# A change to a kernel

A Trainium2 kernel in raw Bass. Each change is traced through the code before it is run; then its result is given, and at the end why.

## The inputs

From the reference program:

~~~python
kernel_name = 'mk_seq_postln_d1_jaxref_r4_c45933'
_drawn_inputs = setup_inputs
def setup_inputs(seed: int=0):
    np.random.seed(seed)
    _w = jnp.asarray
    def _L0_attn_setup():
        import jax, jax.numpy as jnp
        import numpy as np
        K_FACTOR = 0.5
        key = jax.random.key(seed)
        k1, k2, k3, k4 = jax.random.split(key, 4)
        B, S, H, I = (1, 512, 1024, 2752)
        x = jax.random.normal(k1, (B, S, H), dtype=jnp.float32)
        w_gate = jax.random.normal(k2, (I, H), dtype=jnp.float32) * 0.02
        w_up = jax.random.normal(k3, (I, H), dtype=jnp.float32) * 0.02
        w_down = jax.random.normal(k4, (H, I), dtype=jnp.float32) * 0.02
        return {'x': x, 'w_gate': w_gate, 'w_up': w_up, 'w_down': w_down}
    _L0_attn_in = _L0_attn_setup()
    def _L0_ffn_setup():
        import jax, jax.numpy as jnp
        import numpy as np
        LORA_SCALING = 1.0 / 2.0
        def _qlora_linear(x, wq, A, B):
            w = jnp.tile(wq, (1, 4))
            base = x @ w.T
            lora = x @ A.T @ B.T
            return base + lora * LORA_SCALING
        key = jax.random.key(seed)
        ks = jax.random.split(key, 10)
        d, h, r = (1024, 2752, 2)
        return {'x': jax.random.normal(ks[0], (16, 1, d), dtype=jnp.float32), 'w1q': jax.random.normal(ks[1], (h, d // 4), dtype=jnp.float32) * 0.02, 'a1': jax.random.normal(ks[2], (r, d), dtype=jnp.float32) * 0.02, 'b1': jax.random.normal(ks[3], (h, r), dtype=jnp.float32) * 0.02, 'w3q': jax.random.normal(ks[4], (h, d // 4), dtype=jnp.float32) * 0.02, 'a3': jax.random.normal(ks[5], (r, d), dtype=jnp.float32) * 0.02, 'b3': jax.random.normal(ks[6], (h, r), dtype=jnp.float32) * 0.02, 'w2q': jax.random.normal(ks[7], (d, h // 4), dtype=jnp.float32) * 0.02, 'a2': jax.random.normal(ks[8], (r, h), dtype=jnp.float32) * 0.02, 'b2': jax.random.normal(ks[9], (d, r), dtype=jnp.float32) * 0.02}
    _L0_ffn_in = _L0_ffn_setup()
    _d = {'L0_attn_x': _L0_attn_in['x'], 'L0_attn_w_gate': _L0_attn_in['w_gate'], 'L0_attn_w_up': _L0_attn_in['w_up'], 'L0_attn_w_down': _L0_attn_in['w_down'], 'L0_ffn_w1q': _L0_ffn_in['w1q'], 'L0_ffn_a1': _L0_ffn_in['a1'], 'L0_ffn_b1': _L0_ffn_in['b1'], 'L0_ffn_w3q': _L0_ffn_in['w3q'], 'L0_ffn_a3': _L0_ffn_in['a3'], 'L0_ffn_b3': _L0_ffn_in['b3'], 'L0_ffn_w2q': _L0_ffn_in['w2q'], 'L0_ffn_a2': _L0_ffn_in['a2'], 'L0_ffn_b2': _L0_ffn_in['b2']}
    _x0 = _d['L0_attn_x']
    _d['L0_attn_x'] = jax.random.normal(jax.random.fold_in(jax.random.key(seed), 1), (2, 1024, 1024), dtype=_x0.dtype)
    del _x0
    return _d
def setup_inputs(seed=0):
    import zlib
    import numpy as np
    out = dict(_drawn_inputs(seed))
    spreads = {}
    factors = {'L0_ffn_a1': 8.0,
     'L0_ffn_b1': 8.0,
     'L0_ffn_a3': 8.0,
     'L0_ffn_b3': 8.0,
     'L0_ffn_a2': 8.0,
     'L0_ffn_b2': 8.0}
    for name, (base, spread) in spreads.items():
        noise = np.random.default_rng([zlib.crc32(name.encode()), seed]).standard_normal(out[name].shape)
        drawn = base * np.exp(spread * noise) if base else spread * noise
        out[name] = jnp.asarray(drawn.astype(out[name].dtype))
    for name, factor in factors.items():
        out[name] = (out[name] * factor).astype(out[name].dtype)
    return out
~~~

## The kernel

This version passes the check below. Parts that the changes do not touch are left out, as marked.

~~~python
from contextlib import ExitStack
import concourse.bass as bass
from concourse import mybir
F32 = mybir.dt.float32
F32R = mybir.dt.float32r
I8 = mybir.dt.int8
I32 = mybir.dt.int32
ALU = mybir.AluOpType
ACT = mybir.ActivationFunctionType
AX = mybir.AxisListType
P = 128
TOK, H, I = 2048, 1024, 2752
TB = 512
NB = TOK // TB
NT = TB // P
KH = H // P
CW = 512
WIDTHS = (CW, CW, CW, CW, 384, 320)
NJ = len(WIDTHS)
FIRST = [sum(WIDTHS[:j]) for j in range(NJ)]
assert sum(WIDTHS) == I
EW = 344
KEEP_FROM = I // 2
NC = -(-I // P)
TAIL = I - (NC - 1) * P
SQ = 32
GROUPS = P // SQ
RING = 5
SETS = [list(range(FIRST[j] // P, -(-(FIRST[j] + WIDTHS[j]) // P))) for j in range(NJ)]
ROUNDS = 6
BIG = 1.0e30
EPS = 1e-5
NG = NJ * KH
# ... lines 34 to 41 stand in the diff
KQ = HQ // P
IQ = I // Q4
CQ = -(-IQ // P)
LASTQ = IQ - (CQ - 1) * P
HALF = P // 2
PAIR = HALF + LASTQ
R = 2
LORA = 0.5
STEPS = (CQ - 1) * Q4 + Q4 // 2
IB = (CQ - 1) * Q4 * P + Q4 // 2 * PAIR
LR = 96
NW2 = 2 * CQ
UP = 32
QUAD = (0, UP, 2 * UP, 3 * UP)
# ... lines 56 to 61 stand in the diff
    return 0 if b == 0 else 2 * NG + (2 * NG + ND) * (b - 1)
def up_at(b):
    return NG if b == 0 else gate_at(b) + NG + ND
def down_at(b):
    return gate_at(b + 1) + (NG if b < NB - 1 else 0)
LAST_D = down_at(NB - 1)
USED2 = LAST_D + ND
def rows_of(c):
    return P if c < CQ - 1 else PAIR
def steps_of(c):
    return Q4 if c < CQ - 1 else Q4 // 2
def number(h, p, bb):
# ... lines 74 to 79 left out
class Steps:
    def __init__(self, eng, sem):
        self.eng, self.sem, self.base, self.n, self.outer = eng, sem, 0, 0, []
    def mark(self, ins):
        ins.then_inc(self.sem, 1)
# ... lines 85 to 88 left out
    def done_apart(self, passed):
        self.done()
        self.eng.sem_inc(passed, 1)
# ... lines 92 to 98 left out
def program(nc, xT, xtok, wg, wu, wd, w13, w2, a13, a2, b1, b3, b2, out):
    x1 = nc.dram_tensor("x1", (NB, P, NT, H), F32, kind="Internal").ap()
    with ExitStack() as ctx:
        def sem(name):
            return ctx.enter_context(nc.semaphore(name))
        room = 212600
        arena = ctx.enter_context(nc.sbuf_tensor("arena", [P, room], I8))
        start = nc.sbuf_base - room if nc.sbuf_base >= room else 0
        at = {"next": start}
        def sb(name, shape, dt, size, offset=None):
            n = size
            for d in shape[1:]:
                n *= d
            o = at["next"] if offset is None else offset
            if offset is None:
                at["next"] = -(-(o + n) // 32) * 32
                assert at["next"] <= start + room, (name, at["next"] - start)
# ... lines 116 to 125 stand in the diff
        xTl = sb("xTl", [P, KH, TB], F32R, 4)
        wh = sb("wh", [P, RING * CW], F32R, 4)
        wl = sb("wl", [P, RING * CW], F32R, 4)
        x_in_place = sb("x_in_place", [P, KH, TB], F32, 4, offset=at["xTl"])
        w_in_place = sb("w_in_place", [P, RING * CW], F32, 4, offset=at["wl"])
        sgn = sb("sgn", [P, NT, I], I8, 1)
        junkd = sb("junkd", [P, I], I8, 1)
        junka = sb("junka", [P, I // 2], I8, 1)
        ident = sb("ident", [P, P], F32, 4)
        y = sb("y", [P, NT, H], F32, 4, offset=at["hTh"] + YC * TB * 4)
        scr = sb("scr", [P, I // 2], F32, 4)
        mags = sb("mags", [P, NT, NJ], F32, 4)
# ... lines 138 to 161 left out
        def put(name, shape, dt):
# ... lines 163 to 167 left out
            return sb(name, shape, dt, 4, offset=o)
# ... lines 169 to 175 left out
        assert over["at"] <= at["hTh"]
        over["at"] = at["xTh"]
        w2l = put("w2l", [P, CQ, H], F32R)
        w2_in_place = sb("w2_in_place", [P, CQ, H], F32, 4, offset=at["w2l"])
        xa = put("xa", [P, 2, H], F32)
        assert over["at"] <= at["wh"]
        over["at"] = at["hTh"]
        xsh = put("xsh", [P, 2, KQ, TB], F32R)
        xsl = put("xsl", [P, 2, KQ, TB], F32R)
        lx = put("lx", [P, 2, TB], F32R)
        acc = put("acc", [P, 2, R, TB], F32)
        assert over["at"] <= at["y"]
        over["at"] = at["hTl"]
        hq0h = put("hq0h", [P, CQ, TB], F32R)
        hq0l = put("hq0l", [P, CQ, TB], F32R)
        hq1h = put("hq1h", [P, CQ, TB], F32R)
        w13l = put("w13l", [P, 2, 2, 512], F32R)
        assert over["at"] <= at["xTh"]
        over["at"] = at["wh"]
        hq1l = put("hq1l", [P, CQ, TB], F32R)
# ... lines 196 to 198 left out
        fold = (sb("fold0", [P, CQ, TB], F32, 4, offset=at["hq0l"]), sb("fold1", [P, CQ, TB], F32, 4, offset=at["hq1l"]))
        w13_in_place = sb("w13_in_place", [P, 2, 2, 512], F32, 4, offset=at["w13l"])
        ya = (sb("ya0", [P, 2, H], F32, 4, offset=at["w13l"]), sb("ya1", [P, 2, H], F32, 4, offset=at["w13h"]))
# ... lines 202 to 206 left out
        sg = put("sg", [P, 2, TB], F32)
        h2 = put("h2", [P, 2, TB], F32)
# ... lines 209 to 212 left out
        t2s = put("t2s", [P, TB], F32R)
        rest = put("rest", [P, TB], F32)
        sel = put("sel", [P, R, LR], F32)
        assert over["at"] <= at["mags"]
        halves = sb("halves", [P, KH // 2, P], F32, 4, offset=at["rest"])
        b2raw = sb("b2raw", [P, H], F32, 4, offset=at["t2s"])
        def down_done(name, h):
            c = (at[name] - at[h]) // (TB * 4)
            assert c <= YC
            return LAST_D + 2 * (NC - c)
# ... lines 223 to 232 left out
        hi_done, lo_done, pe_used = sem("hi_done"), sem("lo_done"), sem("pe_used")
# ... lines 234 to 236 left out
        squares_done, t_hi, t_lo = sem("squares_done"), sem("t_hi"), sem("t_lo")
        t_in = [sem(f"t_in{i}") for i in range(2)]
# ... lines 239 to 254 left out
            sem("qh_done"), sem("ql_done"), sem("e_done"), sem("e_evac"), sem("out_done"))
        y_in = [sem(f"y_in{i}") for i in range(2)]
        passed_dve, passed_pool, passed_pe, passed_sp = (
            sem("passed_dve"), sem("passed_pool"), sem("passed_pe"), sem("passed_sp"))
        exact_s = sem("exact_s")
        consts, dve_s, act_s, pool_s = sem("consts"), sem("dve_s"), sem("act_s"), sem("pool_s")
        block = ctx.enter_context(nc.Block())
        FRONT, BACK = slice(0, NT - 1), slice(NT - 1, NT)
        def ring(n, cols=CW):
            return slice(n % RING * CW, n % RING * CW + cols)
        def in_chunk(j, t):
            o = NT * FIRST[j] + t * width(j)
# ... lines 267 to 272 stand in the diff
                if n >= RING:
                    sp.wait_ge(pe_used, n - RING + 1)
                sp.sem_inc(passed_sp, 1)
                sp.dma_start(w_in_place[:, ring(n, cols)], src).then_inc(raw_in[n % RING], 16)
            def load_gu(w, base, i):
                load(base + i, w[i, :, 0:width(i // KH)], width(i // KH))
            def load_x(b, k):
                if b:
# ... lines 281 to 306 stand in the diff
                    if b and i < KH - 3:
                        load_x(b, i + 3)
# ... lines 309 to 324 stand in the diff
            load_up(0)
            for b in range(1, NB):
# ... lines 327 to 334 stand in the diff
            def load_w2(d):
                rows = rows_of(d // 2)
# ... lines 337 to 343 stand in the diff
                sp.wait_ge(b_zero, 2)
                for i, src in ((0, b1), (1, b3)):
                    r0 = UP * (2 * half + i) + R * g
                    sp.dma_start(braw[r0:r0 + R, :], src).then_inc(b_in, 16)
                r0 = 32 * g + R * half
                sp.dma_start(b2raw[r0:r0 + R, :], b2).then_inc(b_in, 16)
            def load_xa(b, t):
                sp.wait_ge(x1_out, 16 * NT * (b + 1))
                i = NT * b + t
                if i >= 2:
                    sp.sem_inc(passed_sp, 1)
                    sp.wait_ge(x1t_done, i - 1)
                sp.sem_inc(passed_sp, 1)
                sp.dma_start(xa[:, i % 2, :], x1[b, :, t, :]).then_inc(xa_in[i % 2], 16)
            def load_13(h, p):
                n = PAIRS * h + p
# ... lines 360 to 366 stand in the diff
                for w in range(2):
                    sp.sem_inc(passed_sp, 1)
                    sp.dma_start(w13_in_place[:, n % 2, w, :], w13[p, w, :, :]).then_inc(w13_in[n % 2][w], 16)
            def load_y(b):
                if b % 2 == 0:
                    sp.wait_ge(w13_used, PAIRS * (b // 2 + 1))
                    sp.sem_inc(passed_sp, 1)
                    for i in range(2):
                        sp.dma_start(ya[i][:, :, :], x1[b, :, 2 * i:2 * i + 2, :]).then_inc(y_in[0], 16)
                else:
                    if b == 1:
                        sp.wait_ge(x1_out, 16 * NT * NB)
                    else:
                        sp.wait_ge(out_done, 16 * NT * (b - 1))
                    sp.sem_inc(passed_sp, 1)
# ... lines 382 to 402 stand in the diff
            for i in range(2, 2 * NT):
                load_xa(i // NT, i % NT)
            for h in range(2):
                for p in range(2, PAIRS):
                    load_13(h, p)
                    if p == PAIRS - 2:
                        load_y(2 * h + 1)
                if h == 0:
                    load_xa(2, 0)
                    load_xa(2, 1)
                load_y(2 * h)
                if h == 0:
                    for i in range(2, 2 * NT):
                        load_xa(2 + i // NT, i % NT)
                    for p in range(2):
                        load_13(1, p)
            sp.wait_ge(out_done, 16 * NT * NB)
        @block.gpsimd
        def _(pool):
# ... lines 422 to 429 left out
            def less(hi, lo, landed, done):
                nc.gpsimd.tensor_tensor(lo, landed, hi.bitcast(F32), ALU.subtract).then_inc(done, 1)
            def low(n, hi, lo, landed):
                pool.wait_ge(hi_done, n + 1)
                less(hi, lo, landed, lo_done)
            def low_gu(base, i):
                s = ring(base + i, width(i // KH))
                low(base + i, wh[:, s], wl[:, s], w_in_place[:, s])
# ... lines 438 to 440 left out
            def low_d(b, d):
                n = down_at(b) + d
                s = ring(n)
                if D_ORDER[d // 2] < NC - 1:
                    low(n, wh[:, s], wl[:, s], w_in_place[:, s])
                else:
                    pool.wait_ge(lo_done, n)
                    low(n, wh[TAIL:P, s], wh[TAIL:P, s], w_in_place[TAIL:P, s])
# ... lines 449 to 453 left out
            def low_gate(b):
                for i in range(NG):
# ... lines 456 to 460 left out
            def inv_std(n, whole=slice(0, NT)):
# ... lines 462 to 464 left out
            for i in range(NG):
# ... lines 466 to 469 left out
            for b in range(1, NB):
# ... lines 471 to 473 left out
                for i in range(NG):
# ... lines 475 to 477 left out
            for d in range(ND):
                low_d(NB - 1, d)
                if d >= ND - NW2:
                    e = d - (ND - NW2)
                    c, sl, rows = e // 2, slice((e % 2) * 512, (e % 2 + 1) * 512), rows_of(e // 2)
# ... lines 483 to 514 left out
        def _(act):
            st = Steps(act, act_s)
            def high(landed, count, hi, piece):
                act.wait_ge(landed, count)
                nc.scalar.copy(hi, piece).then_inc(hi_done, 1)
            def high_ring(n, cols):
                high(raw_in[n % RING], 16 * (n // RING + 1), wh[:, ring(n, cols)], w_in_place[:, ring(n, cols)])
            def high_gu(base, i):
                high_ring(base + i, width(i // KH))
            def high_d(b, d):
                high_ring(down_at(b) + d, CW)
            def high_x(b, k):
                act.wait_ge(x_raw[k], 16 * b + 16)
                nc.scalar.copy(xTh[:, k, :], x_in_place[:, k, :]).then_inc(x_hi, 1)
            def evac(b, j):
                for t in range(NT):
                    if t < NT - 1:
                        act.wait_ge(g_done, 3 * NJ * b + 3 * j + t + 1)
                    else:
                        act.wait_ge(pe_used, gate_at(b) + KH * (j + 1))
                    if b == 1:
                        act.wait_ge(u_freed, 8 + 4 * j + t + 1)
                    dst = s0[:, in_chunk(j, t)] if b == 0 else v[:, t, cols(j)]
                    nc.scalar.activation(dst, banks[2 * t + j % 2][:, 0:width(j)], ACT.Silu).then_inc(g_freed, 1)
            def gate(b):
                for j in range(NJ):
                    for i in range(KH):
                        if j == 0:
                            high_x(b, i)
# ... lines 544 to 551 stand in the diff
                    for t in (2, 3):
                        for h in range(2):
                            st.done()
                            ins = nc.scalar.activation(junka[:, :], v[:, t, h * (I // 2):(h + 1) * (I // 2)], ACT.Sign,
                                                       bias=negt[:, t:t + 1], accum_out=ssum[:, t - 2, h:h + 1])
                            st.mark(ins)
                            if t == 2 or h == 0:
                                piece()
                    st.done()
# ... lines 561 to 576 stand in the diff
                act.wait_ge(nb_ready, b + 1)
                for t in range(NT):
                    norm_tile(t, y[:, t, :])
                for t in range(NT):
                    send_tile(b, t, y[:, t, :], x1[b, :, t, :], x1_out)
            def norm_tile(t, whole):
                nc.scalar.activation(whole, whole, ACT.Identity, scale=rstd[:, t:t + 1],
                                     bias=nbias[:, t:t + 1]).then_inc(norm_done, 1)
            def send_tile(n, t, whole, dst, sent):
                act.wait_ge(norm_done, NT * n + t + 1)
                act.dma_start(dst, whole).then_inc(sent, 16)
            def norm_x1(b, t):
# ... lines 589 to 593 left out
            def copy_u(j):
                for t in range(NT):
                    if t < NT - 1:
                        act.wait_ge(u_done, 3 * j + t + 1)
                    else:
                        act.wait_ge(pe_used, up_at(0) + KH * (j + 1))
                    nc.scalar.copy(w0[:, in_chunk(j, t)], banks[2 * t + j % 2][:, 0:width(j)]).then_inc(u0_copied, 1)
# ... lines 601 to 609 left out
                up_0(i)
            ahead = iter(range(RING, NG))
            search(0, lambda: up_0(next(ahead)), (2, 2, 2, 2, 2, 2))
            for i in ahead:
                up_0(i)
            def gate_1():
                for j in range(NJ):
                    for i in range(KH):
                        if j == 0:
                            high_x(1, i)
                        high_gu(gate_at(1), KH * j + i)
                        if i == 2 and j:
# ... lines 622 to 635 stand in the diff
                    high_d(b - 1, d)
                up(b)
            gate_1()
            down_then_up(1)
            for b in range(2, NB):
                gate(b)
# ... lines 642 to 651 stand in the diff
                    nc.scalar.mul(b2s[0:LR, :], b2raw[0:LR, :], LORA).then_inc(b_ready, 1)
                if d >= ND - NW2 - 2 and d < ND - 2:
                    e = d - (ND - NW2 - 2)
                    c, sl, rows = e // 2, slice((e % 2) * 512, (e % 2 + 1) * 512), rows_of(e // 2)
                    act.wait_ge(w2_raw[e], 16)
                    nc.scalar.copy(w2h[0:rows, c, sl], w2_in_place[0:rows, c, sl]).then_inc(w2_hi, 1)
            def high_13(h, p):
                n = PAIRS * h + p
                for w in range(2):
                    act.wait_ge(w13_in[n % 2][w], 16 * (n // 2 + 1))
                    if n == 0 and w == 0:
                        act.wait_ge(pe_used, USED2)
                    nc.scalar.copy(w13h[:, n % 2, w, :], w13_in_place[:, n % 2, w, :]).then_inc(w13_hi, 1)
            def turned_x(i):
# ... lines 666 to 669 left out
                for n in range(2):
                    bank = banks[4 * (i % 2) + 2 * n] if i < 2 * NT else banks[5 + n]
                    nc.scalar.copy(x1T[:, i % 2, 4 * n:4 * n + 4, :].rearrange("p k t -> p (k t)"), bank[:, :])\
                        .then_inc(x1t_ready, 1)
            def high_q(h, c, bb):
                rows = rows_of(c)
                act.wait_ge(f_done, FOLDS * h + 2 * c + bb + 1)
                nc.scalar.copy(hqh[bb][0:rows, c, :], fold[bb][0:rows, c, :]).then_inc(qh_done, 1)
# ... lines 678 to 730 left out
        def _(dve):
# ... lines 732 to 735 left out
            dve.sem_inc(g_freed, 8)
            dve.sem_inc(u_freed, 8)
            dve.wait_ge(consts, 2)
            def step(ins):
                st.mark(ins)
# ... lines 741 to 771 left out
            def search(b):
# ... lines 773 to 833 left out
                dve.sem_inc(passed_dve, 1)
# ... lines 835 to 837 left out
                with dve.Else():
                    dve.sem_inc(exact_s, EXACT)
# ... lines 840 to 889 left out
            def take_down(b1, n):
                dve.wait_ge(x_in, 16 * (b1 + 1))
                for t in range(NT):
                    if t < NT - 1:
                        dve.wait_ge(d_done, 6 * b1 + 3 * n + t + 1)
                    else:
                        dve.wait_ge(pe_used, down_at(b1) + ND - 1 + n)
# ... lines 897 to 899 left out
            def norm_sums(n, tile, tiles=range(NT), whole=slice(0, NT)):
# ... lines 901 to 905 left out
                if tiles[-1] == whole.stop - 1:
                    st.done()
                    if n:
                        dve.wait_ge(norm_done, NT * min(n, 2 * NB - 1))
                        dve.sem_inc(passed_dve, 1)
                    V.tensor_scalar(ve[:, whole], mv[:, whole, 1], EPS, None, ALU.add).then_inc(ve_ready, 1)
            def norm_bias(n, whole=slice(0, NT)):
# ... lines 913 to 923 left out
            def take_up(b):
                masked(b, 0)
                for j in range(NJ):
                    for t in range(NT):
                        s = v[:, t, cols(j)]
                        st.done()
                        if t < NT - 1:
                            dve.wait_ge(u_done, 3 * NJ * b + 3 * j + t + 1)
                        else:
                            dve.wait_ge(pe_used, up_at(b) + KH * (j + 1))
                        V.tensor_tensor(s, banks[2 * t + j % 2][:, 0:width(j)], s, ALU.mult).then_inc(u_freed, 1)
                    turn(b, j)
                    if j < NJ - 1:
# ... lines 937 to 966 stand in the diff
                    w = w0[:, in_chunk(j, t)]
                    dve.wait_ge(w0_ready, 4 * j + t + 1)
                    V.scalar_tensor_tensor(out=w, in0=v[:, t, cols(j)], scalar=tc[:, 0, t:t + 1], in1=w,
                                           op0=ALU.is_ge, op1=ALU.mult).then_inc(u_freed, 1)
            for k in range(KH):
                dve.wait_ge(x_hi, k + 1)
# ... lines 973 to 995 stand in the diff
            def fill(part, value):
                step(V.memset(part, value))
# ... lines 998 to 1003 stand in the diff
                    for p0 in QUAD:
                        fill(part[p0:p0 + n + R, i:i + 1], new[i])
                        fill(part[p0:p0 + n, i:i + 1], old[i])
            fill(sel[:, :, :], 0.0)
            for r in range(R):
                V.memset(sel[:, r, :].rearrange("p (g k) -> p g k", g=3)[:, :, r:r + 1], 1.0).then_inc(sel_ready, 1)
            dve.wait_ge(small_in, 16 * 2)
            dve.wait_ge(b_ready, 2)
            step(V.tensor_scalar(braw[0:LX, :], braw[0:LX, :], split_b[0:LX, 0:1], None, ALU.mult))
            st.done()
            V.scalar_tensor_tensor(out=b13[0:LX, :], in0=b13[0:LX, :].bitcast(F32), scalar=split_b[0:LX, 1:2],
# ... lines 1015 to 1020 left out
            def fold_x(b, t):
# ... lines 1022 to 1032 left out
                tt = slice(t * P, (t + 1) * P)
                step(V.tensor_copy(xsh[:, b % 2, :, tt], xf[:]))
                st.done()
                V.tensor_tensor(xsl[:, b % 2, :, tt], xf[:], xsh[:, b % 2, :, tt].bitcast(F32), ALU.subtract).then_inc(xs_ready, 1)
            def low_rank_x(b):
# ... lines 1038 to 1046 left out
                dve.sem_inc(l_ready, 1)
            def pair(h, p, bb):
# ... lines 1049 to 1056 left out
                if p % 2 == 0:
                    ins = V.tensor_tensor(total, h2[0:rows, 0, :], h2[0:rows, 1, :], ALU.add)
                else:
                    step(V.tensor_tensor(total, total, h2[0:rows, 0, :], ALU.add))
                    st.done()
                    ins = V.tensor_tensor(total, total, h2[0:rows, 1, :], ALU.add)
                if ends(p):
                    ins.then_inc(f_done, 1)
                else:
                    step(ins)
# ... lines 1067 to 1077 left out
            def sums_done():
                st.done()
                dve.sem_inc(acc_ready, 1)
# ... lines 1081 to 1104 left out
            def second(b):
                low_rank_h(b)
                last = b == NB - 1
                for t in range(NT):
# ... lines 1109 to 1114 left out
                    n = NB + b + (last and t == NT - 1)
                    norm_sums(n, lambda t: y_tile(b, t), [t], slice(0, NT) if not last else FRONT if t < NT - 1 else BACK)
                    if last and t == NT - 2:
                        norm_bias(n, FRONT)
                norm_bias(NB + b + last, BACK if last else slice(0, NT))
# ... lines 1120 to 1130 left out
        def _(pe):
            pe.wait_ge(consts, 2)
            def three(dst, ah, al, bh, bl, start, stop):
                nc.tensor.matmul(dst, ah, bh, start=start, stop=False)
                nc.tensor.matmul(dst, ah, bl, start=False, stop=False)
                return nc.tensor.matmul(dst, al, bh, start=False, stop=stop)
            def chunk(b, base, j, done, first_waits, takes_x=False):
                for i in range(KH):
# ... lines 1139 to 1143 left out
                    for t in range(NT):
                        if i == 0:
                            first_waits(t)
                        tt = slice(t * P, (t + 1) * P)
                        ins = three(banks[2 * t + j % 2][:, 0:width(j)], xTh[:, i, tt], xTl[:, i, tt], wh[:, w],
                                    wl[:, w], i == 0, i == KH - 1)
                        if i == KH - 1 and t < NT - 1:
                            ins.then_inc(done, 1)
                    ins.then_inc(pe_used, 1)
            def silu_taken(b, n):
                pe.wait_ge(g_freed, 4 * NJ * (b + 1) + n)
                pe.sem_inc(passed_pe, 1)
            def copied(n):
                pe.wait_ge(u0_copied, n)
            def taken_up(b, n):
                pe.wait_ge(u_freed, 8 + 4 * NJ * b + n)
                pe.sem_inc(passed_pe, 1)
# ... lines 1161 to 1176 left out
                for j in range(NJ):
                    chunk(0, up_at(0), j, u_done,
                          lambda t: silu_taken(0, 4 * j + t + 1) if j < 2 else copied(4 * (j - 2) + t + 1))
            def up(b):
                def waits(j, t):
                    if j < 2:
                        pe.wait_ge(d_evac, 8 * (b - 1) + 4 * j + t + 1)
                        pe.sem_inc(passed_pe, 1)
                    pe.wait_ge(u_freed, 4 * NJ * b + 4 * j + t + 1)
                for j in range(NJ):
                    chunk(b, up_at(b), j, u_done, lambda t: waits(j, t))
            def down(b, bank_waits):
# ... lines 1189 to 1208 stand in the diff
            for i in range(24):
                nc.tensor.transpose(banks[7][:, 0:P], ident[:, :], ident[:, :])
            gate(0)
            up_0()
            for b in range(1, NB):
                if b == 1:
                    gate_1()
                else:
                    gate(b)
                down(b - 1, lambda t, n: silu_taken(b, 4 * n + t + 1))
                up(b)
            down(NB - 1, lambda t, n: taken_up(NB - 1, 4 * (NJ - 2 + n) + t + 1))
            def turn_x(i):
# ... lines 1222 to 1230 left out
                for k in range(KH):
                    bank = banks[4 * (i % 2) + 2 * (k // 4)] if i < 2 * NT else banks[5 + k // 4]
                    ins = nc.tensor.transpose(bank[:, (k % 4) * P:(k % 4 + 1) * P],
                                              xa[:, i % 2, k * P:(k + 1) * P], ident[:, :])
                ins.then_inc(x1t_done, 1)
            def low_rank(i):
# ... lines 1237 to 1239 left out
                pe.sem_inc(passed_pe, 1)
                if t == 0:
# ... lines 1242 to 1245 left out
                    pe.sem_inc(passed_pe, 1)
                for k in range(KH):
                    ins = nc.tensor.matmul(bank[0:LX, t * P:(t + 1) * P], a13s[:, k, :], x1T[:, i % 2, k, :],
                                           start=k == 0, stop=k == KH - 1)
                ins.then_inc(t1_done, 1)
            def pair(h, p, bb):
                s, c, rows, n = number(h, p, bb), p // 2, rows_of(p // 2), PAIRS * h + p
                if p == 0:
                    pe.wait_ge(xs_ready, NT * (2 * h + bb + 1))
                    pe.sem_inc(passed_pe, 1)
                    if bb == 0:
                        pe.wait_ge(l_ready, 2 * h + 1)
                        pe.sem_inc(passed_pe, 1)
# ... lines 1259 to 1265 left out
                    pe.sem_inc(passed_pe, 1)
                xh, xl = xsh[:, bb, :, :], xsl[:, bb, :, :]
                for w in range(2):
                    if bb == 0:
                        pe.wait_ge(w13_lo, 2 * n + w + 1)
                        pe.sem_inc(passed_pe, 1)
                    if p:
                        pe.wait_ge((s_done, h_done)[w], s - 1)
                        pe.sem_inc(passed_pe, 1)
                    for i in range(2):
                        if h and p == bb == 0:
                            pe.wait_ge(e_evac, 4 * NT - 3 + 2 * w + i)
                            pe.sem_inc(passed_pe, 1)
                        if p == 0 and bb == w == i == 1:
                            pe.wait_ge(l_ready, 2 * h + 2)
                            pe.sem_inc(passed_pe, 1)
                        dst = banks[4 * (s % 2) + 2 * w + i][0:rows, :]
                        for k in range(KQ):
                            mm = slice(k * 256 + i * P, k * 256 + i * P + rows)
                            ins = three(dst, w13h[:, n % 2, w, mm], w13l[:, n % 2, w, mm], xh[:, k, :], xl[:, k, :],
                                        k == 0, False)
                if bb == 1:
                    ins.then_inc(w13_used, 1)
                for i in range(2):
                    mm = slice((2 * p + i) * P, (2 * p + i) * P + rows) if p < PAIRS - 1 else \
                        slice(2 * p * P + i * rows, 2 * p * P + (i + 1) * rows)
                    for w, done in enumerate((gg_done, uu_done)):
# ... lines 1293 to 1295 left out
            def low_rank_h(b):
                pe.wait_ge(acc_ready, b + 1)
                pe.sem_inc(passed_pe, 1)
# ... lines 1299 to 1302 left out
                pe.sem_inc(passed_pe, 1)
                for r in range(R):
                    ins = nc.tensor.matmul(banks[4][0:LR, :], sel[:, r, :], acc[:, b % 2, r, :], start=r == 0, stop=r == R - 1)
                ins.then_inc(t2_done, 1)
            def down_2(b, t):
# ... lines 1308 to 1312 left out
                pe.sem_inc(passed_pe, 1)
                tt = slice(t * P, (t + 1) * P)
                for n in range(2):
                    w = slice(n * 512, (n + 1) * 512)
                    for c in range(CQ):
                        rows = rows_of(c)
                        if t == n == 0 and (c == CQ - 1 or c == 0):
                            pe.wait_ge(ql_done, FOLDS * h + 2 * (CQ - 1) + bb + (c == CQ - 1))
                            pe.sem_inc(passed_pe, 1)
                        three(banks[2 * (t % 2) + n][:, :], hqh[bb][0:rows, c, tt], hql[bb][0:rows, c, tt], w2h[0:rows, c, w],
# ... lines 1323 to 1330 left out
                if t == 0:
                    pe.wait_ge(t2_ready, b + 1)
                    pe.sem_inc(passed_pe, 1)
                for n in range(2):
                    nc.tensor.matmul(banks[2 * (t % 2) + n][:, :], t2s[0:LR, tt], b2s[0:LR, n * 512:(n + 1) * 512],
# ... lines 1336 to 1352 left out
def kernel(L0_attn_x, L0_attn_w_gate, L0_attn_w_up, L0_attn_w_down, L0_ffn_w1q, L0_ffn_a1, L0_ffn_b1, L0_ffn_w3q,
# ... lines 1354 to 1358 left out
    def turned(a):
        return np.ascontiguousarray(np.asarray(a).T)
    xT = np.ascontiguousarray(x.reshape(NB, TB, KH, P).transpose(0, 3, 2, 1)).reshape(NB, P, KH * TB)
    xtok = np.ascontiguousarray(x.reshape(NB, NT, GROUPS, SQ, H).transpose(0, 1, 3, 2, 4)).reshape(NB, P, NT, H)
    def by_piece(w):
        w = np.asarray(w).T.reshape(KH, P, I)
        out = np.zeros((NG, P, CW), w.dtype)
# ... lines 1366 to 1386 left out
    a2 = by_step(turned(L0_ffn_a2))
# ... lines 1388 to 1392 left out
    w2t = turned(L0_ffn_w2q)
    w2[:CQ - 1] = w2t[:(CQ - 1) * P].reshape(CQ - 1, P, H)
    for at in (0, HALF):
        w2[CQ - 1, at:at + LASTQ] = w2t[(CQ - 1) * P:]
    a13 = np.zeros((LX, KH, P), a2.dtype)
    for i, a in enumerate((L0_ffn_a1, L0_ffn_a3, L0_ffn_a1, L0_ffn_a3)):
        for g in range(3):
            a13[UP * i + R * g:UP * i + R * (g + 1)] = np.asarray(a).reshape(R, KH, P)
    arrays = {"in_xT": xT, "in_xtok": xtok, "in_wg": by_piece(L0_attn_w_gate), "in_wu": by_piece(L0_attn_w_up),
              "in_wd": np.concatenate([turned(L0_attn_w_down), turned(L0_attn_w_down)[I - TAIL:]]), "in_w13": pieces.reshape(PAIRS, 2, P, KQ * 2 * P), "in_w2": w2,
              "in_a13": np.ascontiguousarray(a13.transpose(2, 1, 0)), "in_a2": a2p,
              "in_b1": low_b(L0_ffn_b1), "in_b3": low_b(L0_ffn_b3), "in_b2": turned(L0_ffn_b2)}
# ... lines 1405 to 1409 left out
    y = r.results[0]["out_y"].reshape(NB, NT, SQ, GROUPS, H).transpose(0, 1, 3, 2, 4)
    return np.ascontiguousarray(y).reshape(2, 1024, 1024)
~~~

## The check

Each version is built for the chip and then run in the instruction-level simulator with its race detector on. The run must end, and the outputs must be finite and agree with the reference within bounds. A version can fail by a data race, a semaphore race, a deadlock, NaN or inf, wrong values, a read of memory that it has not written, or a refusal by the build. The simulator fills memory that was never written with NaN and refuses most reads of bytes that still belong to an earlier tile.

## Change 1, to the kernel above

~~~diff
--- before.py
+++ after.py
@@ -34,8 +34,10 @@
 ND = 2 * NC
 Y_ROWS = NT * H // TB
 YC = NC - Y_ROWS
-SETS_Y = next(j for j in range(NJ) if SETS[j][-1] >= YC)
-D_ORDER = list(range(SETS[NJ - 2][0] - 1, YC - 1, -1)) + SETS[NJ - 2][::-1] + SETS[NJ - 1][::-1] + list(range(YC - 1, -1, -1))
+J_Y = next(j for j in range(NJ) if SETS[j][-1] >= YC)
+J_ORDER = list(range(J_Y, NJ)) + list(range(J_Y - 1, -1, -1))
+D_ORDER = [c for j in J_ORDER for c in SETS[j][::-1]]
+Y_USED = 2 * (NC - SETS[J_Y][0])
 assert TAIL == P // 2 and sorted(D_ORDER) == list(range(NC))
 Q4 = 4
 HQ = H // Q4
@@ -56,6 +58,14 @@
 LX = QUAD[-1] + 3 * R
 PAIRS = STEPS // 2
 FOLDS = 2 * CQ
+SENT_0 = (16, 20, 24, 32, 36, 43)
+CAST_0 = (21, 25, 29, 37, 41, 47)
+def sent_at(b, n):
+    first = SENT_0 if b == 0 else [KH * (j + 2) - 1 for j in range(NJ)]
+    return [(j, n - f) for j, f in enumerate(first) if f <= n < f + GROUPS]
+def cast_at(b, n):
+    first = CAST_0 if b == 0 else [KH * (j + 2) + 2 for j in range(NJ)]
+    return [(j, n - f) for j, f in enumerate(first) if f <= n < f + NT]
 def width(j):
     return WIDTHS[j]
 def gate_at(b):
@@ -116,10 +126,10 @@
             at[name] = o
             return nc.alloc_sbuf_tensor_at(name, shape, dt, offset=o)
         v = sb("v", [P, NT, I], F32, 4)
-        hTh = sb("hTh", [P, NC, TB], F32R, 4)
-        hTl = sb("hTl", [P, NC, TB], F32R, 4)
-        squares = sb("squares", [P, NC, GROUPS, P], F32, 4, offset=at["hTh"])
-        landed = sb("landed", [P, NC, TB], F32, 4, offset=at["hTl"])
+        hTh = sb("hTh", [P, NC * TB], F32R, 4)
+        hTl = sb("hTl", [P, NC * TB], F32R, 4)
+        squares = sb("squares", [P, NC * TB], F32, 4, offset=at["hTh"])
+        landed = sb("landed", [P, NC * TB], F32, 4, offset=at["hTl"])
         s0 = sb("s0", [P, NT * I], F32, 4, offset=at["hTh"])
         w0 = sb("w0", [P, NT * I], F32, 4, offset=at["hTl"])
         xTh = sb("xTh", [P, KH, TB], F32R, 4)
@@ -267,6 +277,14 @@
             return slice(o, o + width(j))
         def cols(j):
             return slice(FIRST[j], FIRST[j] + width(j))
+        def h_part(h, j, g):
+            n = len(SETS[j]) * P
+            o = SETS[j][0] * TB + g * n
+            return h[:, o:o + n]
+        def h_tile(h, c, g):
+            j = next(j for j in range(NJ) if c in SETS[j])
+            m = c - SETS[j][0]
+            return h_part(h, j, g)[:, m * P:(m + 1) * P]
         @block.sync
         def _(sp):
             def load(n, src, cols):
@@ -281,26 +299,21 @@
                     sp.wait_ge(pe_used, gate_at(b) - KH + k + 1)
                 sp.sem_inc(passed_sp, 1)
                 sp.dma_start(x_in_place[:, k, :], xT[b, :, k * TB:(k + 1) * TB]).then_inc(x_raw[k], 16)
-            def send_squares(b, j, half):
-                c = slice(SETS[j][0], SETS[j][-1] + 1)
-                sp.wait_ge(squares_done, NT * (NJ * b + j + 1))
-                sp.sem_inc(passed_sp, 1)
-                for g in range(2 * half, 2 * half + 2):
+            def send_squares(b, n):
+                for j, g in sent_at(b, n):
+                    if g == 0:
+                        sp.wait_ge(squares_done, NT * (NJ * b + j + 1))
+                        sp.sem_inc(passed_sp, 1)
                     for a in range(GROUPS):
-                        sp.dma_start(landed[SQ * a:SQ * (a + 1), c, g * P:(g + 1) * P],
-                                     squares[SQ * g:SQ * (g + 1), c, a, :]).then_inc(t_in[j % 2], 16)
+                        sp.dma_start(h_part(landed, j, g)[SQ * a:SQ * (a + 1), :],
+                                     h_part(squares, j, a)[SQ * g:SQ * (g + 1), :]).then_inc(t_in[j % 2], 16)
             def load_gate(b):
                 for i in range(NG):
                     load_gu(wg, gate_at(b), i)
-                    j = i // KH
-                    if b == 1 and j and i % KH in (5, 6):
-                        send_squares(0, j - 1, i % KH - 5)
-                    if b == 1 and i >= NG - 1:
-                        send_squares(0, NJ - 1, 0)
-                    if b >= 2 and i in (0, 1):
-                        send_squares(b - 1, NJ - 2, i)
-                    if b >= 2 and i in (KH, KH + 1):
-                        send_squares(b - 1, NJ - 1, i - KH)
+                    if b == 1:
+                        send_squares(0, i)
+                    if b >= 2:
+                        send_squares(b - 1, NG + i)
                     if b == 0 and i < KH // 2:
                         load_x(0, 2 * i)
                         load_x(0, 2 * i + 1)
@@ -309,16 +322,15 @@
             def load_up(b):
                 for i in range(NG):
                     load_gu(wu, up_at(b), i)
-                    j = i // KH
-                    if b and j >= 2 and i % KH < 2:
-                        send_squares(b, j - 2, i % KH)
+                    if b:
+                        send_squares(b, i)
                     if b < NB - 1 and i >= NG - 3:
                         load_x(b + 1, i - (NG - 3))
             def load_d(b, d):
                 c, n = D_ORDER[d // 2], d % 2
                 load(down_at(b) + d, wd[c * P:(c + 1) * P, n * 512:(n + 1) * 512], CW)
             def x_tiles(b):
-                sp.wait_ge(pe_used, down_at(b) + 2 * Y_ROWS)
+                sp.wait_ge(pe_used, down_at(b) + Y_USED)
                 sp.sem_inc(passed_sp, 1)
                 sp.dma_start(y[:, :, :], xtok[b, :, :, :]).then_inc(x_in, 16)
             load_gate(0)
@@ -327,8 +339,6 @@
                 load_gate(b)
                 for d in range(ND):
                     load_d(b - 1, d)
-                    if b == 1 and d == 0:
-                        send_squares(0, NJ - 1, 1)
                     if d == 28:
                         x_tiles(b - 1)
                 load_up(b)
@@ -337,7 +347,7 @@
                 sp.dma_start(w2_in_place[0:rows, d // 2, (d % 2) * 512:(d % 2 + 1) * 512],
                              w2[d // 2, 0:rows, (d % 2) * 512:(d % 2 + 1) * 512]).then_inc(w2_raw[d], 16)
             def load_small():
-                sp.wait_ge(t_hi, NC * NB)
+                sp.wait_ge(t_hi, NT * NJ * NB)
                 sp.dma_start(a13s[:, :, :], a13).then_inc(small_in, 16)
                 sp.dma_start(a2raw[:, :, :], a2).then_inc(small_in, 16)
             def load_b(g, half):
@@ -360,7 +370,7 @@
                 if n >= 2:
                     sp.wait_ge(w13_used, n - 1)
                 else:
-                    sp.wait_ge(pe_used, LAST_D + 2 * Y_ROWS)
+                    sp.wait_ge(pe_used, LAST_D + Y_USED)
                 if h and p < 2:
                     sp.sem_inc(passed_sp, 1)
                     sp.wait_ge(out_done, 16 * NT * (2 * h - 1))
@@ -382,21 +392,18 @@
                     sp.dma_start(y[:, :, :], x1[b, :, :, :]).then_inc(y_in[1], 16)
             for d in range(ND):
                 load_d(NB - 1, d)
-                if d in (0, 1):
-                    send_squares(NB - 1, NJ - 2, d)
-                if d in (3, 4):
-                    send_squares(NB - 1, NJ - 1, d - 3)
+                send_squares(NB - 1, NG + d)
                 if d == 5:
                     sp.wait_ge(pe_used, LAST_D)
                 if 5 <= d < 5 + 2 * NW2 and d % 2:
                     load_w2((d - 5) // 2)
-                if d == 8:
+                if 12 <= d < 18:
+                    load_b((d - 12) // 2, d % 2)
+                if d == 18:
                     load_small()
-                if 10 <= d < 16:
-                    load_b((d - 10) // 2, d % 2)
-                if d in (14, 16):
-                    load_xa(0, (d - 14) // 2)
-                if d == 24:
+                if d in (20, 22):
+                    load_xa(0, (d - 20) // 2)
+                if d == 26:
                     x_tiles(NB - 1)
             for p in range(2):
                 load_13(0, p)
@@ -544,8 +551,8 @@
                         high_gu(gate_at(b), KH * j + i)
                         if i == 2 and j:
                             evac(b, j - 1)
-                        if b >= 2 and j < 2 and i == 1:
-                            turned(b - 1, NJ - 2 + j)
+                        if b >= 2:
+                            turned(b - 1, NG + KH * j + i)
             def search(b, piece, behind):
                 for r in range(ROUNDS):
                     act.wait_ge(probe, ROUNDS * b + r + 1)
@@ -561,16 +568,16 @@
                     act.sem_inc(signs, 1)
                     for _ in range(behind[r]):
                         piece()
-            def turned(b, j):
-                act.wait_ge(t_in[j % 2], 16 * GROUPS * GROUPS * (NJ // 2 * b + j // 2 + 1))
-                for c in SETS[j]:
-                    nc.scalar.copy(hTh[:, c, :], landed[:, c, :]).then_inc(t_hi, 1)
+            def turned(b, n):
+                for j, g in cast_at(b, n):
+                    if g == 0:
+                        act.wait_ge(t_in[j % 2], 16 * GROUPS * GROUPS * (NJ // 2 * b + j // 2 + 1))
+                    nc.scalar.copy(h_part(hTh, j, g), h_part(landed, j, g)).then_inc(t_hi, 1)
             def up(b):
                 for j in range(NJ):
                     for i in range(KH):
                         high_gu(up_at(b), KH * j + i)
-                        if i == 1 and j >= 2:
-                            turned(b, j - 2)
+                        turned(b, KH * j + i)
                     if j == 1:
                         norm(b - 1)
             def norm(b):
@@ -622,14 +629,13 @@
                             evac(1, j - 1)
                         if i == 2 and j == 0:
                             copy_u(NJ - 1)
-                        if j and i == KH - 1:
-                            turned(0, j - 1)
+                        turned(0, KH * j + i)
             def down_then_up(b):
                 for d in range(3):
                     high_d(b - 1, d)
+                    if b == 1:
+                        turned(0, NG + d)
                 evac(b, NJ - 1)
-                if b == 1:
-                    turned(0, NJ - 1)
                 ahead = iter(range(3, ND))
                 search(b, lambda: high_d(b - 1, next(ahead)), (1, 2, 2, 1, 1, 1))
                 for d in ahead:
@@ -642,10 +648,7 @@
                 down_then_up(b)
             for d in range(ND):
                 high_d(NB - 1, d)
-                if d == 1:
-                    turned(NB - 1, NJ - 2)
-                if d == 6:
-                    turned(NB - 1, NJ - 1)
+                turned(NB - 1, NG + d)
                 if d == 29:
                     act.wait_ge(b_in, 16 * 18)
                     nc.scalar.mul(b13[0:LX, :], braw[0:LX, :], LORA).then_inc(b_ready, 1)
@@ -937,30 +940,32 @@
                         masked(b, j + 1)
                     if j == 0:
                         norm_bias(b - 1)
-                    turned(b, j)
+                    else:
+                        turned(b, j - 1)
             def turn(b, j):
-                if b and j == SETS_Y:
+                if b and j == J_Y:
                     dve.wait_ge(x1_out, 16 * NT * b)
                     dve.sem_inc(passed_dve, 1)
+                o, n = SETS[j][0] * TB, len(SETS[j]) * TB
+                into = squares[:, o:o + n].rearrange("p (a c u) -> p c a u", a=GROUPS, u=P)
                 for t in range(NT):
                     dve.wait_ge(u_freed, 8 + 4 * NJ * b + 4 * j + t + 1)
                     src = w0[:, in_chunk(j, t)] if b == 0 else v[:, t, cols(j)]
                     full, tt = width(j) // P, slice(SQ * t, SQ * (t + 1))
-                    c = SETS[j][0]
-                    ins = V.transpose(squares[:, c:c + full, :, tt],
+                    ins = V.transpose(into[:, 0:full, :, tt],
                                       src[:, 0:full * P].rearrange("p (c a u) -> p c a u", a=GROUPS, u=SQ))
                     if width(j) % P:
                         step(ins)
                         for a in range(0, GROUPS, 2):
-                            ins = V.transpose(squares[:, NC - 1, a:a + 2, tt],
+                            ins = V.transpose(into[:, full, a:a + 2, tt],
                                               src[:, full * P:width(j)].rearrange("p (a u) -> p a u", u=SQ))
                             if not a:
                                 step(ins)
                     ins.then_inc(squares_done, 1)
             def turned(b, j):
-                for c in SETS[j]:
-                    dve.wait_ge(t_hi, NC * b + c + 1)
-                    V.tensor_tensor(hTl[:, c, :], landed[:, c, :], hTh[:, c, :].bitcast(F32),
+                for g in range(NT):
+                    dve.wait_ge(t_hi, NT * (NJ * b + j) + g + 1)
+                    V.tensor_tensor(h_part(hTl, j, g), h_part(landed, j, g), h_part(hTh, j, g).bitcast(F32),
                                     ALU.subtract).then_inc(t_lo, 1)
             def mask_w0(j):
                 for t in range(NT):
@@ -973,23 +978,26 @@
                 V.tensor_tensor(xTl[:, k, :], x_in_place[:, k, :], xTh[:, k, :].bitcast(F32), ALU.subtract).then_inc(x_lo, 1)
             take_gate_0()
             search(0)
-            mask_w0(0)
-            turn(0, 0)
+            for j in range(2):
+                mask_w0(j)
+                turn(0, j)
             for j in range(NJ - 2):
                 take_gate(1, j)
-                turned(0, j)
-                mask_w0(j + 1)
-                turn(0, j + 1)
-            mask_w0(NJ - 1)
-            turn(0, NJ - 1)
+                mask_w0(j + 2)
+                turn(0, j + 2)
+                if j:
+                    turned(0, j - 1)
+            turned(0, NJ - 3)
             take_gate(1, NJ - 2)
             turned(0, NJ - 2)
+            turned(0, NJ - 1)
             take_gate(1, NJ - 1)
-            turned(0, NJ - 1)
             for b in range(1, NB):
                 if b > 1:
                     for j in range(NJ):
                         take_gate(b, j)
+                        if j == 0:
+                            turned(b - 1, NJ - 1)
                 search(b)
                 norm_sums(b - 1, lambda t: y[:, t, :])
                 take_up(b)
@@ -998,6 +1006,7 @@
                 st.done()
             V.memset(braw[:, :], 0.0).then_inc(b_zero, 1)
             V.memset(b2raw[0:LR, :], 0.0).then_inc(b_zero, 1)
+            turned(NB - 1, NJ - 1)
             for part, new, old, n in ((split_b, (LORA, -1.0), (0.0, 1.0), 2 * R), (split_x, (1.0, -1.0), (0.0, 1.0), R)):
                 for i in range(2):
                     fill(part[:, i:i + 1], old[i])
@@ -1189,20 +1198,21 @@
                 for d in range(ND):
                     c, n = D_ORDER[d // 2], d % 2
                     pe.wait_ge(lo_done, down_at(b) + d + 1)
-                    if n == 0:
-                        pe.wait_ge(t_lo, NC * b + c + 1)
+                    j = next(j for j in range(NJ) if c == SETS[j][-1]) if any(c == m[-1] for m in SETS) else None
+                    if n == 0 and j is not None:
+                        pe.wait_ge(t_lo, NT * (NJ * b + j + 1))
                         pe.sem_inc(passed_pe, 1)
                     w = ring(down_at(b) + d)
                     for t in range(NT):
                         if d < 2:
                             bank_waits(t, n)
-                        tt = slice(t * P, (t + 1) * P)
+                        hi, lo = h_tile(hTh, c, t), h_tile(hTl, c, t)
                         dst, first, last = banks[2 * t + n][:, :], d < 2, d >= ND - 2
                         if c < NC - 1:
-                            ins = three(dst, hTh[:, c, tt], hTl[:, c, tt], wh[:, w], wl[:, w], first, last)
+                            ins = three(dst, hi, lo, wh[:, w], wl[:, w], first, last)
                         else:
-                            nc.tensor.matmul(dst, hTh[:, c, tt], wh[:, w], start=first, stop=False)
-                            ins = nc.tensor.matmul(dst, hTl[:, c, tt], wh[:, w], start=False, stop=last)
+                            nc.tensor.matmul(dst, hi, wh[:, w], start=first, stop=False)
+                            ins = nc.tensor.matmul(dst, lo, wh[:, w], start=False, stop=last)
                         if last and t < NT - 1:
                             ins.then_inc(d_done, 1)
                     ins.then_inc(pe_used, 1)
~~~

### Trace

**Step 1. Hunks in order.**
- Constants: `J_Y`, `J_ORDER`, a new `D_ORDER`, `Y_USED`.
- Schedules `SENT_0`, `CAST_0`, `sent_at`, `cast_at`.
- `hTh`, `hTl`, `squares`, `landed` become flat; `h_part`, `h_tile` index them.
- SP: `send_squares` is spread over pieces, one `g` at a time, on `t_in[j % 2]`. `x_tiles` and `load_13` wait for `Y_USED`. `load_small`, `load_b`, `load_xa` move.
- ACT: `turned` casts one part at each piece, incrementing `t_hi`.
- DVE: `turn` writes the new layout; `turned` runs later and per part, incrementing `t_lo`.
- PE: `down` waits `t_lo` once per set and reads `h_tile`.

**Step 2. Constants.** NC = 22, YC = 14. SETS are 0-3, 4-7, 8-11, 12-15, 16-18, 19-21. J_Y = 3, so `D_ORDER` is 15..12, 18..16, 21..19, 11..0, a permutation of 22. `Y_USED` = 2*(22-12) = 20. The first ten chunks are exactly sets 3, 4 and 5, so 20 pieces free positions 12 to 21, which contain `y` from position 14.

**Step 3. Is the layout consistent?** Set 4 starts at word 16*512 = 8192, part size 384, ending at 9728 = 19*512. `in_chunk(4, t)` starts at 4*2048 = 8192 as well, and set 5 at 4*2432 = 9728. So `w0` and `s0` keep matching their sets. `into` is viewed "p (a c u) -> p c a u": part a, chunk c, token u. The DMA moves rows 32g of part a to rows 32a of part g, contiguous on both sides. `h_tile` reads part g, chunk m. The block transpose comes out as before. For width 320, `full` is 2, and the two tail transposes fill a = 0,1 and a = 2,3 of the last chunk, so nothing there is unwritten. The SBUF total does not change.

**Step 4. Cast over squares.** `hTh` part g overlies squares part a = g, which four sends read. ACT waits at g = 0 for `16 * GROUPS * GROUPS * (...)`, the total of all sixteen sends, before any cast of the set. If that count is met only by set j's own sends, the overwrite is safe. This makes the identity of the increments important.

**Step 5. Can sends of j+2 meet the wait of j?** Both use `t_in[j % 2]`. The send of j+2 waits only for `squares_done`. Another order comes from the ring: `load` of piece s waits `pe_used` >= s-4 (relative), so pieces up to s-5 are finished. ACT performs `turned` after `high` of its own piece c, so a finished piece c+1 proves the wait passed. The ring therefore orders the pair when s >= c+6.

For b >= 1 the first send is 8(j+2)-1 and the first cast 8(j+2)+2. Set j+2 is sent at c+13, so it is ordered.

For b = 0:
- j=1: cast 25, j=3 sent at 32, needed 31. Ordered.
- j=2: cast 29, j=4 sent at 36, needed 35. Ordered.
- j=3: cast 37, j=5 sent at 43, needed 43. Ordered.
- j=0: cast 21, j=2 sent at 24, needed 27. The ring does not order it.

**Step 6. Does another chain order j=2 behind cast 0?** After piece 24 is issued, `pe_used` proves only piece 19. ACT needs only to have cast pieces through 19; `turned(0, 21)` may be ahead of it. The other gate is `squares_done` >= 12, from `turn(0, 2)`. In the new DVE order the j = 0 trip is `take_gate(1, 0)`, `mask_w0(2)`, `turn(0, 2)`, with no `turned` because of `if j:`. `turned(0, 0)` comes in the next trip. `take_gate(1, 0)` follows `evac(1, 0)`, which ACT issues at piece 10. `mask_w0(2)` waits `w0_ready` >= 12; the Pool product is in left-out lines, but its input `u0_copied` is complete by piece 2 of `gate_1`. No printed line ties it to piece 21.

In the removed code set 0 was sent at pieces 13 and 14, its wait stood at 15, and set 2 went out at 29: the ring closed it. Here it does not.

**Step 7. What can happen on the semaphore.** Set 0 issues 16 DMAs at pieces 16 to 19, total 256. ACT waits for 256. Set 2 starts 4 DMAs at piece 24, adding up to 64 on the same semaphore. The Trainium skill on DMA says two DMAs in flight sharing a semaphore let a wait pass before the earlier data has all landed, and that completion is not FIFO per issuing engine. Four intervening loads are not taken here as proof of set 0's landing. So a wait of 256 can be met by set 2's increments, if no other order stands between them.

**Step 8. Cast schedule and hangs.** Set 5 of b = 0 casts at 47 to 50; the last three fall at d = 0..2, where `turned(0, NG + d)` stands. DVE `turned(0, 5)` precedes `take_gate(1, 5)`, whose evac is after those casts. No cycle. For b = 3, set 5 is sent at d = 7..10 and cast at d = 10..13; PE needs chunk 21 at d = 14. The load of d = 10 needs piece 5 finished, which uses set 3 only. `load_b` at d = 12 needs `b_zero`, reached after `turned(3, 4)`, cast at d = 2..5. `load_small` needs `t_hi` 96, from casts ending at d = 13, while SP stands at d = 18 and ACT can reach 13. These close.

**Step 9. PE waits.** The first chunk visited in each set is its last one, equal to `m[-1]`, so the `t_lo` wait of 4*(6b+j+1) precedes any read. `t_lo` counts in set order 0..5 on DVE; waiting for set 3 includes earlier sets. Closed.

**Step 10. `down_done` unchanged.** It returns LAST_D + 2*(NC-c), but a chunk now spreads over its set. `hq0l` at position 6 would get 32, while chunk 4 finishes at 36. No printed line calls it. The phase-two producers of `fold`, `xsh` and `acc` depend on PE work after `down(NB - 1)`, and matmuls complete in order, so no fault can be asserted here.

**Step 11. Weighing.** Layout, values and liveness hold. The one fault in printed lines is `t_in[0]`: set 2's sends at piece 24 are not ordered behind ACT's set 0 wait at 21, where all sibling pairs satisfy the ring bound. A detector of unordered increments is expected to report it during gate 1. The residual doubt is the unseen Pool schedule behind `w0_ready`, which could supply the order.

Verdict before the run: it fails with a semaphore race (chance of passing: 36 in 100).

### Result

The version passed the check. It also gave the right result on a Trainium2 chip.

## Why change 1 passed

A near version deadlocked:

~~~text
DeadlockException: Deadlock detected!
simulate(): machine quiescent with 54 timeline(s) still parked — deadlock:
  core 0 I-18199: parked on SemWait { wait: SyncWait { sync_type: semaphore, id: 134, ant_name: Some("lo_done"), wait_mode: sem_ge_imm, wait_value: Some(530), wait_reg: None }, receive_overhead_ns: 29 }
  core 0 I-2247: parked on SemWait { wait: SyncWait { sync_type: semaphore, id: 161, ant_name: Some("b_zero"), wait_mode: sem_ge_imm, wait_value: Some(2), wait_reg: None }, receive_overhead_ns: 0 }
[cut]
~~~

From that version to this one:

~~~diff
--- before.py
+++ after.py
@@ -943,6 +943,4 @@
                     else:
                         turned(b, j - 1)
-                if b == NB - 1:
-                    turned(b, NJ - 1)
             def turn(b, j):
                 if b and j == J_Y:
@@ -1009,4 +1007,5 @@
             V.memset(braw[:, :], 0.0).then_inc(b_zero, 1)
             V.memset(b2raw[0:LR, :], 0.0).then_inc(b_zero, 1)
+            turned(NB - 1, NJ - 1)
             for part, new, old, n in ((split_b, (LORA, -1.0), (0.0, 1.0), 2 * R), (split_x, (1.0, -1.0), (0.0, 1.0), R)):
                 for i in range(2):
~~~

The place most easily broken is the last block's set 5. `CAST_0` is not used for b = 3: `cast_at(3, n)` starts at 58, so with NG = 48 the four casts fall at d = 10 to 13. SP issues `load_d` for d = 12 and then enters `load_b`, whose `sp.wait_ge(b_zero, 2)` holds back the load of d = 13.

In the near version `turned(b, NJ - 1)` ended `take_up`, before the two memsets that raise `b_zero`. DVE needed `t_hi` 96 for g = 3. ACT makes that cast only after `high_d` of d = 13, which needs the load SP had not issued. The cycle is DVE, ACT, SP, DVE.

The message fits: one wait is `b_zero` 2, and `lo_done` 530 is LAST_D + 13 + 1 with LAST_D = 96 + 3 * 140 = 516, likely PE's wait for d = 13.

Here `turned(NB - 1, NJ - 1)` stands after both memsets. Before them DVE needs only `turned(3, 4)`, cast at d = 2 to 5, so SP passes d = 12. PE first needs set 5 at d = 14. The deciding rule, that an in-order stream must not wait on work behind its own later signal, comes from the code. The pass and the correct chip result were both run.

The trace in hindsight. The forecast was wrong. Steps 5 and 6 recount correctly: set 2 is sent at piece 24, whose load proves only piece 19, while set 0 is cast at 21. Step 7 then turned "No printed line ties it to piece 21" into a fault: "So a wait of 256 can be met by set 2's increments." It assumed that `squares_done` 12, which SP must see before set 2 is sent, carries no order after set 0 landed. That was shown only for the printed lines, not for the Pool schedule behind `w0_ready`. The printed ring bound does not close the pair either; the run reported no such race.

Step 7 also miscounts "Four intervening loads": the loads of pieces 20 to 24 make five, since `send_squares(0, 24)` follows the load of piece 24. The argument does not depend on it.

The skill page's warning on two DMAs sharing a semaphore makes the pattern a risk, and step 11 ranked it as the expected failure.

Step 8 did close the real danger with correct numbers, d = 10 to 13 and 14. It did not state that `turned(NB - 1, NJ - 1)` after `b_zero` is what makes this so.

To carry over. When casts or sends are spread over ring pieces, check each blocking wait inside the load loop against the piece numbers: the signal it needs must not sit behind work that needs a later piece. An order that a ring count fails to prove is an open question rather than a fault.
